# A change to a kernel

A Trainium2 kernel in raw Bass. Each change is traced through the code before it is run; then its result is given, and at the end why.

## The inputs

From the reference program:

~~~python
kernel_name = 'mk_vit_tower_d2_tok_img256_r4_5aeefe'
~~~

The reference program's inputs, by name, type and shape:

~~~text
x: float32 [128, 1, 84, 84]
L0_tok_weight: float32 [1600, 64]
L0_tok_bias: float32 [64]
L0_attn_Wq: float32 [64, 64]
L0_attn_Wk: float32 [64, 64]
L0_attn_Wv: float32 [64, 64]
L0_ffn_hl_w: float32 [4, 16, 64]
L0_ffn_hl_b: float32 [4, 16]
L0_ffn_wq: float32 [4, 4, 16, 16]
L0_ffn_wk: float32 [4, 16, 16]
L0_ffn_wv: float32 [4, 16, 16]
L0_ffn_gate_w: float32 [4, 4, 64]
L0_ffn_gate_b: float32 [4, 4]
L0_ffn_ln_g: float32 [16]
L0_ffn_ln_b: float32 [16]
L0_ffn_fc1_w: float32 [16, 16]
L0_ffn_fc1_b: float32 [16]
L0_ffn_fc2_w: float32 [16, 16]
L0_ffn_fc2_b: float32 [16]
L0_ffn_fnorm_g: float32 [16]
L0_ffn_fnorm_b: float32 [16]
L0_ffn_fgate_w: float32 [4, 64]
L1_attn_Wq: float32 [64, 64]
L1_attn_bq: float32 [64]
L1_attn_Wk: float32 [64, 64]
L1_attn_bk: float32 [64]
L1_attn_Wv: float32 [64, 64]
L1_attn_bv: float32 [64]
L1_attn_Wo: float32 [64, 64]
L1_attn_bo: float32 [64]
L1_ffn_W1: float32 [64, 256]
L1_ffn_b1: float32 [256]
L1_ffn_Wg: float32 [256, 8]
L1_ffn_bg: float32 [8]
L1_ffn_Wd: float32 [8, 256, 64]
L1_ffn_bd: float32 [8, 64]
~~~

## The kernel

This version passes the check below. Parts that the changes do not touch are left out, as marked.

~~~python
import concourse.bass as bass
from concourse import mybir
from contextlib import ExitStack
B, S, D = 128, 5, 64
PH, PW, SW = 64, 25, 12
PAIRS = (SW * (S - 1) + PW + 1) // 2
STEPS = SW // 2
NH, DH, NE = 4, 16, 4
NC = NE * NH
HID, E = 256, 8
KC = HID // 128
EPS, EPS_FFN = 1e-5, 1e-8
S0 = 3
S1 = S - S0
WARM_GATES = 42
WN = E * D + E
VW = 2 * D + NH
FW = VW + NE * NC
HALF = E // 2 * D
WA_N = E + HALF
POOL_TOKENS, ACT_TOKEN, DVE_TOKEN = (0, 2), 3, 1
XCHUNKS = [(7, 9), (9, 12), (12, 18), (18, 24), (24, 30), (30, PAIRS), (0, 4), (4, 7)]
W_LAST = 2 * 2 * D
W_AT = [W_LAST + D, 0, 2 * D] + [W_LAST + D + 2 * D * (j - 2) for j in range(3, STEPS)]
WSPLIT = W_LAST
def table(*entries):
    at, found = 0, {}
    for name, count in entries:
        found[name] = (at, count)
        at += count
    return found, at
TOKB, N_TOKB = table(("tok_b", S * D), ("ones", 128))
WA, N_WA = table(("q", D), ("k", D), ("v", D), ("centre", D))
WB, N_WB = table(("hl_t", D + 1), ("hl", D), ("centre", D), ("mean", NH), ("bd_vt", D), ("bd_g", NE * NC), ("bd_q", NE * D),
                 ("bd_k", D), ("fc1", D), ("fc2", D), ("ln_g", 1), ("ln_b", 1), ("fn_g", 1), ("fn_b", 1),
                 ("fg_block", NH * NH), ("fg_t", NH))
WC, N_WC = table(("q", D), ("k", D), ("bk", 1), ("bq", 1), ("v", D), ("bv", 1), ("o_t", D), ("bo", D),
                 ("ones", 128), ("w1", HID))
ROWS, N_ROWS = table(("gate_b", NC), ("bg", E), ("first", E), ("ln_g", D), ("ln_b", D),
                     ("fn_g", D), ("fn_b", D))
def vit_tower_kernel(nc: bass.Bass, x: bass.AP, w_tok: bass.AP, tokb: bass.AP, ident_in: bass.AP, wa: bass.AP,
# ... lines 42 to 44 left out
    ALU = mybir.AluOpType
    ACT = mybir.ActivationFunctionType
    X = mybir.AxisListType.X
    ctx = ExitStack()
    with ctx:
        def sb(name, shape, dt=fp32):
            return ctx.enter_context(nc.sbuf_tensor(name, shape, dt))
        def sem(name):
            return ctx.enter_context(nc.semaphore(name))
        x_sb = sb("x_sb", [128, PAIRS, B])
        wt_sb = sb("wt_sb", [128, D + STEPS * 2 * D])
        tokb_sb = sb("tokb_sb", [1, N_TOKB])
        ident = sb("ident", [128, 128])
        wa_sb = sb("wa_sb", [D, N_WA])
        wb_sb = sb("wb_sb", [D + 1, N_WB])
# ... lines 60 to 78 left out
        hb = sb("hb", [B, S, D])
        st = sb("st", [B, S, 6])
# ... lines 81 to 91 left out
        v_sb = sb("v_sb", [B, S, D])
        ab_sb = sb("ab_sb", [B, S, 2])
        prod = sb("prod", [B, S, S, D])
        pvp = sb("pvp", [B, S, S, D])
# ... lines 96 to 99 left out
        att = sb("att", [B, S0, D])
# ... lines 101 to 166 left out
        psum = ctx.enter_context(nc.psum_tensor("psum", [128, 8, 512], fp32))
        bank = [psum[:, i, :] for i in range(8)]
        def part(tile, tab, name, n=None):
            a, c = tab[name]
            return tile[0:n, a:a + c] if n else tile[:, a:a + c]
        wt_in = [sem("wt_in0"), sem("wt_in1")]
        x_in = [sem(f"x_in{m}") for m in range(len(XCHUNKS))]
        tokb_in = sem("tokb_in")
        ident_in_s = sem("ident_in_s")
        wa_in = sem("wa_in")
        wb_in = sem("wb_in")
        wc_in = sem("wc_in")
        rows_in = sem("rows_in")
        onehot_in = sem("onehot_in")
        bd_in = sem("bd_in")
        gate_rows_in = sem("gate_rows_in")
        wd_in = sem("wd_in")
        idle_ready = sem("idle_ready")
        tok_done = sem("tok_done")
        h_ready = sem("h_ready")
        h_hi_mm = sem("h_hi_mm")
        h_hi = sem("h_hi")
        var_ready = sem("var_ready")
        rstd_ready = sem("rstd_ready")
        xa_lo = sem("xa_lo")
        xa_hi = sem("xa_hi")
        turned_lo = sem("turned_lo")
        turned_hi = sem("turned_hi")
        aT_lo = sem("aT_lo")
        aT_hi = sem("aT_hi")
        prep_mm = sem("prep_mm")
        prep_cp = sem("prep_cp")
        qv_hi_mm = sem("qv_hi_mm")
        qv_lo_mm = sem("qv_lo_mm")
        prod_lo = sem("prod_lo")
        q_hi_ready = sem("q_hi_ready")
        v_ready = sem("v_ready")
        v_ab = sem("v_ab")
        sprod_hi = sem("sprod_hi")
        hb_ready = sem("hb_ready")
        p_ready = sem("p_ready")
        pvp_hi = sem("pvp_hi")
        sc_ready = sem("sc_ready")
        exp_ready = sem("exp_ready")
        sxv_mm = sem("sxv_mm")
        fq_mm = sem("fq_mm")
        sxv_act = sem("sxv_act")
        sxv_dve = sem("sxv_dve")
        fq_ready = sem("fq_ready")
        fprod_ready = sem("fprod_ready")
        pads_ready = sem("pads_ready")
        pads_mm = sem("pads_mm")
        resid_mm = sem("resid_mm")
        resid_ready = sem("resid_ready")
# ... lines 221 to 257 left out
        dve_step = sem("dve_step")
# ... lines 259 to 262 left out
        def over(ap, n, at):
            shape = list(ap.shape)
            return ap.unsqueeze(at).broadcast_to(shape[:at] + [n] + shape[at:])
        LO, HI = slice(0, S0), slice(S0, S)
        def gate_products(engine, s):
            n = (s + 1) * NE
            return engine.tensor_tensor(gprod[s][:, 0:n, :].rearrange("b k (f h) -> b k f h", h=NH),
                                        gt[:, 0:s + 1, :].rearrange("b t (e f h) -> b (t e) f h", e=NE, h=NH),
                                        over(fp[:, s, 0:s + 1, :].rearrange("b t (e h) -> b (t e) h", h=NH), NE, 2),
                                        ALU.mult)
        def mixed_products(engine, t):
            return engine.tensor_tensor(mixp[:, t, t:S, :].rearrange("b s (n d) -> b s n d", n=NH),
                                        over(sxv[:, t, D:2 * D].rearrange("b (n d) -> b n d", n=NH), S - t, 1),
                                        over(pc[:, t:S, t, :], DH, 3), ALU.mult)
        @block.sync
        def _(sp):
            def load_x(m):
                a, b = XCHUNKS[m]
                sp.dma_start(x_sb[:, a:b, :], x[:, a:b, :]).then_inc(x_in[m], 16)
# ... lines 282 to 287 left out
            for m in range(3, len(XCHUNKS)):
                load_x(m)
            sp.dma_start(ident[:, :], ident_in).then_inc(ident_in_s, 16)
            sp.dma_start(wb_sb[:, :], wb).then_inc(wb_in, 16)
            sp.dma_start(wc_sb[:, :], wc).then_inc(wc_in, 16)
# ... lines 293 to 296 left out
            sp.dma_start(wd_sb[:, :, :], wd).then_inc(wd_in, 16)
            for i, (a, b) in enumerate(((0, S - 1), (S - 1, S))):
                sp.wait_ge(fin_ready, i + 1)
                sp.dma_start(out[:, a:b, :], fin[:, a:b, :]).then_inc(out_done[i], 16)
# ... lines 301 to 303 left out
        def _(pool):
            G = nc.gpsimd
            MUL = ALU.mult
            pool.dma_start(tokb_sb[:, :], tokb).then_inc(tokb_in, 16)
            def attention(k, src):
                pool.wait_ge(h_ready, 2 * k - 1)
                pool.wait_ge(q_hi_ready, k)
                for s in range(S1):
                    last = G.tensor_tensor(prod[:, S0 + s, :, :], over(q_hi[:, s, :], S, 1), src[:, :, :], MUL)
                last.then_inc(sprod_hi, 1)
                if k == 2:
                    G.tensor_tensor(hb[:, :, :], h[:, :, :], over(a1_c[:, 1:1 + D], S, 1), ALU.add).then_inc(hb_ready, 1)
                pool.wait_ge(v_ready, k)
                pool.wait_ge(p_ready, k)
                for s in range(S0, S):
                    last = G.tensor_tensor(pvp[:, s, :, :], v_sb[:, :, :], over(p[:, s, :], D, 2), MUL)
                last.then_inc(pvp_hi, 1)
            attention(1, h)
            pool.wait_ge(rows_in, 16)
            for s in range(S):
                last = G.tensor_copy(gprod[s][:, (s + 1) * NE, :], part(rows_sb, ROWS, "gate_b"))
            last.then_inc(gate_b_ready, 1)
            pool.wait_ge(sxv_act, 2)
            pool.wait_ge(sxv_dve, 1)
            for i, s in enumerate((4, 3)):
                n = s + 1
                pool.wait_ge(fq_ready, i + 1)
                G.tensor_tensor(fprod[s][:, :, :].rearrange("b t (e c) -> b t e c", e=NE),
                                over(fq_hi[:, s - S0, :].rearrange("b (e c) -> b e c", e=NE), n, 1),
# ... lines 333 to 345 left out
            G.tensor_tensor(fo[:, :, :], xh[:, :, :].rearrange("b (s n) d -> b s (n d)", n=NH),
                            over(part(rows_sb, ROWS, "fn_b"), S, 1), ALU.add).then_inc(fo_ready, 1)
            attention(2, h)
            pool.wait_ge(wsel_ready, 1)
            pool.wait_ge(y_first_in, 1)
            for half in range(2):
                if half == 1:
                    pool.wait_ge(y_second_in, 1)
                e = slice(half * E // 2, (half + 1) * E // 2)
                for i, s in enumerate(POOL_TOKENS):
                    G.tensor_tensor(yprod[:, s, e, :], y_sb[:, i, half, :].rearrange("b (e c) -> b e c", c=D),
                                    over(wsel[:, s, e], D, 2), MUL).then_inc(yprod_pool, 1)
        @block.tensor
        def _(pe):
            def mm(o, lhsT, rhs, start=True, stop=True, **k):
                return nc.tensor.matmul(o, lhsT, rhs, start=start, stop=stop, **k)
            def keep_warm(n, spare=7):
                for _ in range(n):
                    mm(bank[spare][:, :], idle[:, :], idle[:, 0:1].broadcast_to([128, 512]))
            def turn(k, src, wait_lo, n_lo, wait_hi, n_hi, hi_first=False):
                for lo in ((False, True) if hi_first else (True, False)):
                    pe.wait_ge(*((wait_lo, n_lo) if lo else (wait_hi, n_hi)))
                    for s in range(S)[LO if lo else HI]:
                        o = bank[1][0:D, s * B:(s + 1) * B] if lo else bank[2][0:D, (s - S0) * B:(s - S0 + 1) * B]
                        last = nc.tensor.transpose(o, src[:, s, :], ident[:, :])
                    last.then_inc(turned_lo if lo else turned_hi, 1)
            def attention(k, w, extra):
                n = 2 * D + extra
                pe.wait_ge(aT_hi, [0, 1, 5][k])
                for s in range(S0, S):
                    last = mm(bank[4][:, (s - S0) * n:(s - S0 + 1) * n], aT[0:D, s, :], w[:, 0:n])
                last.then_inc(qv_hi_mm, 1)
                pe.wait_ge(aT_lo, [0, 1, 5][k])
                for s in range(S0):
                    last = mm(bank[3][:, s * n:(s + 1) * n], aT[0:D, s, :], w[:, 0:n])
                last.then_inc(qv_lo_mm, 1)
            def attended_hi(k, residual):
                hi = bank[2][:, 0:S1 * D]
                mm(hi, ident[:, :], residual[:, HI, :], stop=False)
                pe.wait_ge(pvp_hi, k)
                for t in range(S):
                    last = mm(hi, ident[:, :], pvp[:, HI, t, :], start=False, stop=(t == S - 1))
                last.then_inc(h_hi_mm, 1)
            pe.wait_ge(idle_ready, 1)
            keep_warm(7)
            h_ps = bank[0]
            centre = part(wa_sb, WA, "centre")
            pe.wait_ge(wt_in[0], 16)
            order = [q for a, b in XCHUNKS for q in range(a, b)]
            chunk = {a: m for m, (a, _) in enumerate(XCHUNKS)}
            for i, q in enumerate(order):
                m, j = divmod(q, STEPS)
                if q in chunk:
                    pe.wait_ge(x_in[chunk[q]], 16)
                if i == 2:
                    pe.wait_ge(wt_in[1], 16)
                lo = m - 2 if j == 0 else m - 1
                w0 = W_LAST if j == 0 else W_AT[j]
                if lo < 0:
                    w0 -= lo * D
                    lo = 0
                hi = min(m, S - 1)
                last = mm(h_ps[:, lo * D:(hi + 1) * D], x_sb[:, q, :], wt_sb[:, w0:w0 + (hi + 1 - lo) * D],
                          start=(i == 0), stop=(i == PAIRS - 1), skip_group_check=True)
                if i == 17:
                    pe.wait_ge(tokb_in, 16)
                    mm(h_ps[:, 0:S * D], part(tokb_sb, TOKB, "ones"), part(tokb_sb, TOKB, "tok_b"), start=False,
                       stop=False, skip_group_check=True)
                if i == 18:
                    pe.wait_ge(wa_in, 16)
# ... lines 416 to 434 left out
            pe.wait_ge(ident_in_s, 16)
            turn(1, h, h_ready, 1, h_ready, 1, hi_first=True)
            keep_warm(2)
            pe.wait_ge(prep_cp, 3)
            attention(1, a0_w, 0)
            pe.wait_ge(prep_cp, 4)
            n = FW - D + NE * D
# ... lines 442 to 451 left out
            mm(bank[0][:, 193:193 + D], part(wc_sb, WC, "bv", D).broadcast_to([D, B]), part(wc_sb, WC, "o_t", D),
               stop=False)
            mm(bank[0][:, 193:193 + D], part(wc_sb, WC, "ones", 1), part(wc_sb, WC, "bo", 1), start=False)
            mm(bank[0][:, 300:300 + NH], part(wb_sb, WB, "fn_b", D).broadcast_to([D, B]),
               part(wb_sb, WB, "fg_t", D)).then_inc(prep_mm, 1)
            keep_warm(2)
            pe.wait_ge(prep_cp, 6)
            mm(bank[0][0:D, 0:D], a1_t1[:, :], centre)
            mm(bank[0][0:D, D:2 * D + 2], centre, a1_y[:, :]).then_inc(prep_mm, 1)
            keep_warm(4)
            pe.wait_ge(prep_cp, 7)
            mm(bank[0][0:D, 0:D], a1_u[:, :], centre).then_inc(prep_mm, 1)
            keep_warm(6)
            attended_hi(1, h)
            keep_warm(10)
            turn(2, xa, xa_lo, 1, xa_hi, 1)
            keep_warm(1)
            pe.wait_ge(prep_cp, 5)
            pe.wait_ge(aT_lo, 2)
            for s in range(S):
                if s == S0:
                    pe.wait_ge(aT_hi, 2)
                last = mm(bank[3 + s // 2][:, (s % 2) * FW:(s % 2 + 1) * FW], aT[:, s, :], wf[:, 0:FW])
                if s in (1, 3, 4):
                    last.then_inc(sxv_mm, 1)
            for s, o in ((4, bank[6][:, 0:NE * D]), (0, bank[0][:, 0:NE * D]), (1, bank[0][:, NE * D:2 * NE * D]),
# ... lines 478 to 488 left out
            for n in range(NH):
                last = mm(y_ps[:, :, n * DH:(n + 1) * DH], onehot_sb[:, n, :], sxc[:, :, n * DH:(n + 1) * DH],
                          start=(n == 0), stop=False, skip_group_check=True)
            last.then_inc(resid_mm, 1)
            keep_warm(10)
            pe.wait_ge(pads_ready, 1)
            mm(bank[4][0:1, 0:1], pads[:, :], ones_col[:, :]).then_inc(pads_mm, 1)
            keep_warm(WARM_GATES)
            pe.wait_ge(resid_ready, 1)
            for t, ready, n in ((0, mixp_dve, 1), (2, mixp_pool, 1), (1, mixp_dve, 2), (3, mixp_pool, 2), (4, mixp_pool, 3)):
                pe.wait_ge(ready, n)
                last = mm(bank[5][:, t * D:S * D], ident[:, :], mixp[:, t, t:S, :], start=False, stop=(t == 4),
                          skip_group_check=True)
            last.then_inc(y_mm, 1)
            keep_warm(9)
            xh_s = xh[:, :, :].rearrange("b (s n) d -> b s (n d)", n=NH)
            turn(3, xh_s, xa_lo, 2, xa_hi, 2)
            keep_warm(1)
            fc1, fc2 = part(wb_sb, WB, "fc1"), part(wb_sb, WB, "fc2")
            pe.wait_ge(aT_lo, 3)
            mm(bank[3][0:D, 0:S0 * B], fc1, aT[:, LO, :]).then_inc(fc1_ready, 1)
            pe.wait_ge(aT_hi, 3)
            mm(bank[4][0:D, 0:S1 * B], fc1, aT[:, HI, :]).then_inc(fc1_ready, 1)
            pe.wait_ge(f1_ready, 1)
            for rows, bk in ((LO, 5), (HI, 6)):
                mm(bank[bk][:, 0:(rows.stop - rows.start) * D], ident[:, :], f1[:, rows, :], stop=False,
                   skip_group_check=True)
            for i, (rows, bk) in enumerate(((LO, 5), (HI, 6))):
                pe.wait_ge(hT_ready, i + 1)
                for j, s in enumerate(range(S)[rows]):
                    last = mm(bank[bk][:, j * D:(j + 1) * D], hT[:, s, :], fc2, start=False, skip_group_check=True)
                last.then_inc(fc2_ready, 1)
            keep_warm(4)
            yc_s = yc[:, :, :].rearrange("b (s n) d -> b s (n d)", n=NH)
            turn(4, yc_s, yc_ready, 1, yc_ready, 2)
            keep_warm(1)
            pe.wait_ge(aT_lo, 4)
            for s in range(S):
                if s == S0:
                    pe.wait_ge(aT_hi, 4)
                last = mm(bank[0][:, s * NC:(s + 1) * NC], aT[0:D, s, :], fgw[:, :])
            last.then_inc(fgl_mm, 1)
            keep_warm(14)
            turn(5, h, h_ready, 3, h_ready, 3, hi_first=True)
            keep_warm(2)
            attention(2, a1_w, 2)
            keep_warm(26)
            pe.wait_ge(hb_ready, 1)
            attended_hi(2, hb)
            keep_warm(2)
            pe.wait_ge(h_ready, 4)
            pe.wait_ge(h_hi, 2)
            mm(bank[7][:, 0:S * D], ident[:, :], h[:, :, :], stop=False)
            keep_warm(5, spare=0)
            turn(6, xa, xa_lo, 3, xa_hi, 3)
            keep_warm(1, spare=0)
            w1 = WC["w1"][0]
            pe.wait_ge(aT_lo, 6)
            for c in range(KC):
                mm(bank[3 + c][:, 0:S0 * B], wc_sb[:, w1 + c * 128:w1 + (c + 1) * 128], aT[:, LO, :]).then_inc(w1_ready, 1)
            pe.wait_ge(aT_hi, 6)
            for c in range(KC):
                mm(bank[5 + c][:, 0:S1 * B], wc_sb[:, w1 + c * 128:w1 + (c + 1) * 128], aT[:, HI, :]).then_inc(w1_ready, 1)
            pe.wait_ge(wd_in, 16)
            def output(o, s, a, b, start=True):
                for c in range(KC):
                    last = mm(o, gT[:, c, s, :], wd_sb[:, c, a:b], start=(start and c == 0), stop=(c == KC - 1),
                              skip_group_check=not start)
                return last
            for s in range(S):
                if s in (0, S0):
                    pe.wait_ge(gT_ready, 2 if s == 0 else 4)
                output(bank[1 + s][:, 0:WA_N], s, 0, WA_N).then_inc(y_first, 1)
            output(bank[6][:, 0:HALF], DVE_TOKEN, WA_N, WN).then_inc(y_dve, 1)
            for i, s in enumerate(POOL_TOKENS):
                last = output(bank[0][:, i * HALF:(i + 1) * HALF], s, WA_N, WN)
            last.then_inc(y_pool, 1)
# ... lines 566 to 569 left out
            turned_w = bank[1 + POOL_TOKENS[-1]][0:S * E, WA_N:WA_N + B]
            nc.tensor.transpose(turned_w, wsel[:, :, :].rearrange("b s e -> b (s e)"), ident[:, :]).then_inc(wsel_turned, 1)
            pe.wait_ge(yprod_act, 1)
            output(bank[1 + ACT_TOKEN][:, 0:HALF], ACT_TOKEN, WA_N, WN).then_inc(y_act, 1)
            output(bank[7][:, S * D:(S + 1) * D], S - 1, WN - D, WN, start=False)
            pe.wait_ge(wselT_ready, 1)
            pe.wait_ge(bd_in, 16)
            mm(bank[7][:, 0:S * D], wselT[:, :], bd_sb[:, :], start=False).then_inc(y_last, 1)
        @block.scalar
        def _(act):
            A = nc.scalar
            steps = [0]
            def inverse_std(k, out_, tmp, var, scale, eps):
                act.wait_ge(var_ready, k)
                A.activation(tmp, var, ACT.Ln, bias=eps[:, :], scale=scale).then_inc(act_step, 1)
                steps[0] += 1
                act.wait_ge(act_step, steps[0])
                A.activation(out_, tmp, ACT.Exp, scale=-0.5).then_inc(rstd_ready, 1)
            def evacuate(lo, k, g=None, b=None):
                act.wait_ge(turned_lo if lo else turned_hi, k)
                n = S0 if lo else S1
                src = bank[1 if lo else 2][0:D, 0:n * B].rearrange("d (s b) -> d s b", b=B)
                dst = aT[0:D, LO if lo else HI, :]
                if g is None:
                    A.copy(dst, src).then_inc(aT_lo if lo else aT_hi, 1)
                else:
                    A.activation(dst, src, ACT.Identity, scale=g, bias=b).then_inc(aT_lo if lo else aT_hi, 1)
            def exponent(k, out_, in_, scale=1.0):
                act.wait_ge(sc_ready, k)
                A.activation(out_, in_, ACT.Exp, scale=scale).then_inc(exp_ready, 1)
            def attention(k, k_var, extra):
                evacuate(False, [0, 1, 5][k])
                evacuate(True, [0, 1, 5][k])
                n = 2 * D + extra
                hi = bank[4][:, 0:S1 * n].rearrange("b (s c) -> b s c", c=n)
                lo = bank[3][:, 0:S0 * n].rearrange("b (s c) -> b s c", c=n)
                act.wait_ge(qv_hi_mm, k)
                A.copy(q_hi[:, :, :], hi[:, :, 0:D]).then_inc(q_hi_ready, 1)
                if k == 1:
                    A.preload_act_table_set("natural_log_exp_and_others")
                inverse_std(k_var, rstd[:, :], lnv[:, :], ag[:, :, 1], 1.0, c_eps)
                act.wait_ge(rstd_ready, k_var)
                for s in range(S0, S):
                    A.activation(v_sb[:, s, :], hi[:, s - S0, D:2 * D], ACT.Copy, scale=rstd[:, s:s + 1])
                if extra:
                    A.copy(ab_sb[:, HI, :], hi[:, :, 2 * D:n])
                act.wait_ge(prod_lo, k)
                if extra:
                    A.copy(ab_sb[:, LO, :], lo[:, :, 2 * D:n]).then_inc(v_ab, 1)
                for s in range(S0):
                    last = A.activation(v_sb[:, s, :], lo[:, s, D:2 * D], ACT.Copy, scale=rstd[:, s:s + 1])
                last.then_inc(v_ready, 1)
            def take_hi(k):
                act.wait_ge(h_hi_mm, k)
                A.copy(h[:, HI, :], bank[2][:, 0:S1 * D].rearrange("b (s d) -> b s d", d=D)).then_inc(h_hi, 1)
            A.preload_act_table_set("gelu_and_others")
            act.wait_ge(prep_mm, 1)
            A.copy(a0_t1[:, :], bank[3][0:D, 0:D]).then_inc(prep_cp, 1)
            act.wait_ge(prep_mm, 2)
            A.copy(a0_u[:, :], bank[3][0:D, 0:D]).then_inc(prep_cp, 1)
            act.wait_ge(prep_mm, 3)
            A.copy(a0_w[:, :], bank[3][0:D, 0:2 * D]).then_inc(prep_cp, 1)
            act.wait_ge(tok_done, 1)
            A.activation(h[:, :, :], bank[0][:, 0:S * D].rearrange("b (s d) -> b s d", d=D), ACT.Gelu).then_inc(h_ready, 1)
            act.wait_ge(prep_mm, 4)
            A.copy(f_r[:, :], bank[6][0:D, 0:FW - D + NE * D]).then_inc(prep_cp, 1)
            attention(1, 1, 0)
            act.wait_ge(prep_mm, 5)
            A.copy(wf[:, D:], bank[6][0:D + 1, 0:FW + NE * D])
# ... lines 639 to 695 left out
            for c in range(KC):
                act.wait_ge(w1_ready, 1 + c)
                A.activation(gT[:, c, LO, :], bank[3 + c][:, 0:S0 * B].rearrange("p (s b) -> p s b", b=B),
                             ACT.Gelu).then_inc(gT_ready, 1)
            for c in range(KC):
                act.wait_ge(w1_ready, 3 + c)
                A.activation(gT[:, c, HI, :], bank[5 + c][:, 0:S1 * B].rearrange("p (s b) -> p s b", b=B),
                             ACT.Gelu).then_inc(gT_ready, 1)
            act.wait_ge(gT_ready, 4)
            A.preload_act_table_set("natural_log_exp_and_others")
            for i, s in enumerate(POOL_TOKENS):
                act.wait_ge(y_first, s + 1)
                last = A.copy(y_sb[:, i, 0, :], bank[1 + s][:, E:WA_N])
            last.then_inc(y_first_in, 1)
            exponent(7, me[:, :, :], mt[:, :, :])
            def weigh(first, src):
                for e in range(E // 2):
                    last = A.activation(yprod[:, ACT_TOKEN, first + e, :], src[:, e * D:(e + 1) * D], ACT.Copy,
                                        scale=wsel[:, ACT_TOKEN, first + e:first + e + 1])
                return last
            act.wait_ge(wsel_ready, 1)
            weigh(0, bank[1 + ACT_TOKEN][:, E:WA_N]).then_inc(yprod_act, 1)
# ... lines 718 to 724 left out
        def _(dve):
            V = nc.vector
            MUL, ADD, SUB = ALU.mult, ALU.add, ALU.subtract
            steps = [0]
            def step(ins):
                steps[0] += 1
                ins.then_inc(dve_step, 1)
                return steps[0]
            def done(n):
                dve.wait_ge(dve_step, n)
            def link(ins):
                done(step(ins))
            V.memset(idle[:, :], 0.0).then_inc(idle_ready, 1)
            V.memset(aT[D:D + 1, :, :], 1.0)
            V.memset(hT[D:D + 1, :, :], 1.0)
            V.memset(fs[:, :, :, :], -1e30)
            V.memset(ones_col[:, :], 1.0)
            V.memset(c_eps[:, :], EPS)
            link(V.memset(c_epsf[:, :], EPS_FFN))
            def statistics(k_var, k_hi=0):
                for s in range(S):
                    if k_hi and s == S0:
                        dve.wait_ge(h_hi, k_hi)
                    last = V.bn_stats(st[:, s, :], h[:, s, :])
                link(last)
                for s in range(S):
                    last = V.bn_aggr(ag[:, s, :], st[:, s, :])
                last.then_inc(var_ready, 1)
                dve.wait_ge(var_ready, k_var)
            def normalise(k_var, k_hi):
                statistics(k_var, k_hi)
                link(V.tensor_tensor(xc[:, :, :], h[:, :, :], over(ag[:, :, 0], D, 2), SUB))
                dve.wait_ge(rstd_ready, k_var)
                V.tensor_tensor(xa[:, LO, :], xc[:, LO, :], over(rstd[:, LO], D, 2), MUL).then_inc(xa_lo, 1)
                V.tensor_tensor(xa[:, HI, :], xc[:, HI, :], over(rstd[:, HI], D, 2), MUL).then_inc(xa_hi, 1)
            def evacuate(lo, k):
                dve.wait_ge(turned_lo if lo else turned_hi, k)
                n = S0 if lo else S1
                V.tensor_copy(aT[0:D, LO if lo else HI, :],
                              bank[1 if lo else 2][0:D, 0:n * B].rearrange("d (s b) -> d s b", b=B)
                              ).then_inc(aT_lo if lo else aT_hi, 1)
            def attention(k, k_var, k_exp, residual):
                statistics(k_var)
                dve.wait_ge(qv_lo_mm, k)
                n = 2 * D if k == 1 else 2 * D + 2
                V.tensor_tensor(prod[:, LO, :, :],
                                over(bank[3][:, 0:S0 * n].rearrange("b (s c) -> b s c", c=n)[:, :, 0:D], S, 2),
                                over(h[:, :, :], S0, 1), MUL).then_inc(prod_lo, 1)
                dve.wait_ge(prod_lo, k)
                n_lo = step(V.tensor_reduce(sc[:, LO, :], prod[:, LO, :, :], X, ADD))
                dve.wait_ge(rstd_ready, k_var)
                n_rr = step(V.tensor_tensor(rr[:, :, :], over(rstd[:, :], S, 2), over(rstd[:, :], S, 1), MUL))
                if k == 2:
                    dve.wait_ge(v_ab, 1)
                    n = step(V.tensor_tensor(ab[:, :], ab_sb[:, :, 0], rstd[:, :], MUL))
                    n2 = step(V.tensor_tensor(ab2[:, :], ab_sb[:, :, 1], rstd[:, :], MUL))
                    done(n)
                    link(V.tensor_scalar(ab[:, :], ab[:, :], a1_c[:, 0:1], None, ADD))
                    n_rr = step(V.tensor_tensor(abst[:, :, :], over(ab[:, :], S, 2), over(ab2[:, :], S, 1), ADD))
                dve.wait_ge(sprod_hi, k)
                link(V.tensor_reduce(sc[:, HI, :], prod[:, HI, :, :], X, ADD))
                link(V.tensor_tensor(sc[:, :, :], sc[:, :, :], rr[:, :, :], MUL))
                if k == 2:
                    link(V.tensor_tensor(sc[:, :, :], sc[:, :, :], abst[:, :, :], ADD))
                link(V.tensor_reduce(mx[:, :], sc[:, :, :], X, ALU.max))
                V.tensor_tensor(sc[:, :, :], sc[:, :, :], over(mx[:, :], S, 2), SUB).then_inc(sc_ready, 1)
                dve.wait_ge(exp_ready, k_exp)
                link(V.tensor_reduce(sm[:, :], p[:, :, :], X, ADD))
                link(V.reciprocal(sm[:, :], sm[:, :]))
                scale = float(D) ** -0.5 if k == 1 else 1.0
                V.scalar_tensor_tensor(p[:, :, :], p[:, :, :], scale, over(sm[:, :], S, 2), MUL, MUL).then_inc(p_ready, 1)
                dve.wait_ge(p_ready, k)
                dve.wait_ge(v_ready, k)
                link(V.tensor_tensor(pvp[:, LO, :, :], over(v_sb[:, :, :], S0, 1), over(p[:, LO, :], D, 3), MUL))
                link(V.tensor_reduce(att[:, :, :], pvp[:, LO, :, :].rearrange("b s t d -> b s d t"), X, ADD))
                if k == 2:
                    dve.wait_ge(hb_ready, 1)
                return V.tensor_tensor(h[:, LO, :], residual[:, LO, :], att[:, :, :], ADD)
            dve.wait_ge(h_ready, 1)
            attention(1, 1, 1, h).then_inc(h_ready, 1)
            dve.wait_ge(h_ready, 2)
            normalise(2, 1)
            evacuate(False, 2)
            dve.wait_ge(sxv_mm, 1)
            V.tensor_copy(sxv[:, 0:2, :], bank[3][:, 0:2 * FW].rearrange("b (s c) -> b s c", c=FW)[:, :, 0:VW]
                          ).then_inc(sxv_dve, 1)
            dve.wait_ge(sxv_dve, 1)
            q4 = {0: bank[0][:, 0:NE * D], 1: bank[0][:, NE * D:2 * NE * D], 2: bank[2][:, 0:NE * D]}
            order = {0: 3, 1: 3, 2: 5}
            n_prod = {}
            for s in range(S0):
                dve.wait_ge(fq_mm, order[s])
# ... lines 817 to 822 left out
            def score_sums(s):
                return V.tensor_reduce(fs[:, s, 0:s + 1, :].rearrange("b t c -> b (t c)"),
                                       fprod[s][:, :, :].rearrange("b t (c d) -> b (t c) d", d=DH), X, ADD)
            blocks = ((LO, S0), (HI, S))
            def by_key(t, g):
                return t[:, blocks[g][0], 0:blocks[g][1], :].rearrange("b s t c -> b s c t")
            def key_max(g):
                return V.tensor_reduce(fm[:, blocks[g][0], :], by_key(fs, g), X, ALU.max)
            def less_max(g):
                rows, n = blocks[g]
                V.tensor_tensor(fs[:, rows, 0:n, :], fs[:, rows, 0:n, :], over(fm[:, rows, :], n, 2), SUB
                                ).then_inc(sc_ready, 1)
            def key_sum(g):
                return V.tensor_reduce(fr[:, blocks[g][0], :], by_key(fp, g), X, ADD)
            def inverse(g):
                return V.reciprocal(fr[:, blocks[g][0], :], fr[:, blocks[g][0], :])
            def normal(g):
                rows, n = blocks[g]
                return V.tensor_tensor(fp[:, rows, 0:n, :], fp[:, rows, 0:n, :], over(fr[:, rows, :], n, 2), MUL)
            def gate_sums(s):
                return V.tensor_reduce(lg[:, s, :], gprod[s][:, :, :].rearrange("b k c -> b c k"), X, ADD)
            for s in range(S0):
                done(n_prod[s])
                last = score_sums(s)
            link(last)
            n_max = step(key_max(0))
            dve.wait_ge(fprod_ready, 1)
# ... lines 850 to 893 left out
            def fix(ins):
                fixes[0] += 1
                ins.then_inc(fix_step, 1)
                dve.wait_ge(fix_step, fixes[0])
# ... lines 898 to 920 left out
            def by_gate(t):
                return t[:, :, :].rearrange("b s (e h) -> b s e h", h=NH)
# ... lines 923 to 975 left out
            for i, (rows, bk) in enumerate(((LO, 3), (HI, 4))):
                if i == 1:
                    dve.wait_ge(aT_hi, 3)
                    n_m1T.append(step(V.tensor_scalar(m1T[:, HI, :], aT[0:D, HI, :], 0.0, None, ALU.not_equal)))
                dve.wait_ge(fc1_ready, i + 1)
                done(n_m1T[i])
# ... lines 982 to 985 left out
            done(n_m1)
            for i, (rows, bk) in enumerate(((LO, 5), (HI, 6))):
                dve.wait_ge(fc2_ready, i + 1)
                n = rows.stop - rows.start
                n_y.append(step(V.tensor_tensor(y_s[:, rows, :], bank[bk][:, 0:n * D].rearrange("b (s d) -> b s d", s=n),
                                                m1[:, rows, :], MUL)))
            n_s1, n_sq = [], []
            for i, g in enumerate(halves):
                done(n_y[i])
                n_s1.append(step(V.tensor_reduce(s1[:, g], y[:, g, :], X, ADD)))
            for i, g in enumerate(halves):
                done(n_s1[i])
                V.scalar_tensor_tensor(yc[:, g, :], over(s1[:, g], DH, 2), -1.0 / DH, y[:, g, :], MUL, ADD
                                       ).then_inc(yc_ready, 1)
            for i, g in enumerate(halves):
                dve.wait_ge(yc_ready, i + 1)
                n_sq.append(step(V.tensor_tensor(sq[:, g, :], yc[:, g, :], yc[:, g, :], MUL)))
            for i, g in enumerate(halves):
                done(n_sq[i])
                last = V.tensor_reduce(s2[:, g], sq[:, g, :], X, ADD)
# ... lines 1006 to 1013 left out
            done(n_fgp)
            link(V.tensor_reduce(fg[:, :, :], fgp[:, :, :, :], X, ADD))
            link(V.tensor_reduce(fgm[:, :], fg[:, :, :], X, ALU.max))
            V.tensor_tensor(fg[:, :, :], fg[:, :, :], over(fgm[:, :], NH, 2), SUB).then_inc(sc_ready, 1)
            dve.wait_ge(exp_ready, 5)
            link(V.tensor_reduce(fgr[:, :], fge[:, :, :], X, ADD))
            link(V.reciprocal(fgr[:, :], fgr[:, :]))
            link(V.tensor_tensor(fge[:, :, :], fge[:, :, :], over(fgr[:, :], NH, 2), MUL))
            dve.wait_ge(fo_ready, 1)
            fo3 = fo[:, :, :].rearrange("b s (n d) -> b (s n) d", n=NH)
            link(V.tensor_tensor(yc[:, :, :], fo3, over(fge[:, :, :].rearrange("b s n -> b (s n)"), DH, 2), MUL))
            V.tensor_tensor(h[:, :, :], h[:, :, :], yc[:, :, :].rearrange("b (s n) d -> b s (n d)", n=NH), ADD
                            ).then_inc(h_ready, 1)
            dve.wait_ge(h_ready, 3)
            attention(2, 5, 6, hb).then_inc(h_ready, 1)
            dve.wait_ge(h_ready, 4)
            normalise(6, 2)
            evacuate(True, 6)
            dve.wait_ge(y_first, S)
            dve.wait_ge(y_first_in, 1)
            V.tensor_tensor(ml[:, :, :], psum[:, 1:1 + S, 0:E], over(part(rows_sb, ROWS, "bg"), S, 1), ADD
                            ).then_inc(ml_ready, 1)
            dve.wait_ge(ml_ready, 1)
            link(V.tensor_reduce(mlm[:, :], ml[:, :, :], X, ALU.max))
            V.tensor_tensor(mt[:, :, :], ml[:, :, :], over(mlm[:, :], E, 2), SUB).then_inc(sc_ready, 1)
            dve.wait_ge(sc_ready, 7)
            n_code = step(V.scalar_tensor_tensor(mt2[:, :, :], mt[:, :, :], 0.0, over(part(rows_sb, ROWS, "first"), S, 1),
# ... lines 1041 to 1051 left out
            dve.wait_ge(wsel_ready, 1)
            def weigh(s, first, n, src):
                return step(V.tensor_tensor(yprod[:, s, first:first + n, :], src.rearrange("b (e c) -> b e c", e=n),
                                            over(wsel[:, s, first:first + n], D, 2), MUL))
            def expert_sums(s):
                return step(V.tensor_reduce(ysum[:, s, :], yprod[:, s, :, :].rearrange("b e c -> b c e"), X, ADD))
            base = bank[7][:, 0:S * D].rearrange("b (s d) -> b s d", s=S)
            weigh(DVE_TOKEN, 0, E // 2, bank[1 + DVE_TOKEN][:, E:WA_N])
# ... lines 1060 to 1079 left out
def kernel(**inputs):
# ... lines 1081 to 1096 left out
    def heads(w):
        m = np.zeros((NH, w.shape[1], NH, w.shape[2]), f)
        for n in range(NH):
            m[n, :, n, :] = w[n]
        return m.reshape(NH * w.shape[1], NH * w.shape[2])
    def same(w):
        return heads(np.broadcast_to(w, (NH, DH, DH)))
    def row(a, b):
        return np.concatenate([a, b.reshape(1, -1)], axis=0)
    def pack(tab, n, rows, **blocks):
        a = np.zeros((rows, n), f)
        for name, block in blocks.items():
            block = block if block.ndim == 2 else block.reshape(-1, 1)
            a[:block.shape[0], tab[name][0]:tab[name][0] + block.shape[1]] = block
        return a
    def all_rows(v):
        return np.broadcast_to(v.reshape(1, -1), (128, v.size))
    tokb = pack(TOKB, N_TOKB, 1, tok_b=np.tile(i["L0_tok_bias"], S)[None], ones=np.ones((1, 128), f))
    wa = pack(WA, N_WA, D, q=i["L0_attn_Wq"], k=i["L0_attn_Wk"], v=i["L0_attn_Wv"].T,
              centre=(np.eye(D) - 1.0 / D).astype(f))
    hl, hb = i["L0_ffn_hl_w"].reshape(D, D), i["L0_ffn_hl_b"].reshape(-1)
# ... lines 1118 to 1127 left out
    wb = pack(WB, N_WB, D + 1, hl_t=np.concatenate([hl, hb[:, None]], axis=1), hl=row(hl.T, hb),
# ... lines 1129 to 1132 left out
              fc1=row(same(i["L0_ffn_fc1_w"].T), np.tile(i["L0_ffn_fc1_b"], NH)),
              fc2=row(same(i["L0_ffn_fc2_w"].T), np.tile(i["L0_ffn_fc2_b"], NH)),
              ln_g=np.tile(i["L0_ffn_ln_g"], NH), ln_b=np.tile(i["L0_ffn_ln_b"], NH),
              fn_g=np.tile(i["L0_ffn_fnorm_g"], NH), fn_b=np.tile(i["L0_ffn_fnorm_b"], NH),
# ... lines 1137 to 1140 left out
    rows = pack(ROWS, N_ROWS, 128, gate_b=all_rows(i["L0_ffn_gate_b"].T), bg=all_rows(i["L1_ffn_bg"]),
                first=all_rows(np.arange(E, 0, -1, dtype=f)),
                ln_g=all_rows(np.tile(i["L0_ffn_ln_g"], NH)), ln_b=all_rows(np.tile(i["L0_ffn_ln_b"], NH)),
                fn_g=all_rows(np.tile(i["L0_ffn_fnorm_g"], NH)), fn_b=all_rows(np.tile(i["L0_ffn_fnorm_b"], NH)))
# ... lines 1145 to 1152 left out
    for name, a in (("x", x), ("w_tok", tok), ("tokb", tokb), ("ident", np.eye(128, dtype=f)), ("wa", wa), ("wb", wb),
# ... lines 1154 to 1156 left out
        args.append(nc.dram_tensor(f"in_{name}", a.shape, _mybir.dt.from_np(a.dtype), kind="ExternalInput").ap())
    args.append(nc.dram_tensor("out_0", (B, S, D), _mybir.dt.from_np(np.dtype(f)), kind="ExternalOutput").ap())
# ... lines 1159 to 1162 left out
~~~

## The check

Each version is built for the chip and then run in the instruction-level simulator with its race detector on. The run must end, and the outputs must be finite and agree with the reference within bounds. A version can fail by a data race, a semaphore race, a deadlock, NaN or inf, wrong values, a read of memory that it has not written, or a refusal by the build. The simulator fills memory that was never written with NaN and refuses most reads of bytes that still belong to an earlier tile.

## Change 1, to the kernel above

~~~diff
--- before.py
+++ after.py
@@ -12,6 +12,7 @@
 EPS, EPS_FFN = 1e-5, 1e-8
 S0 = 3
 S1 = S - S0
+KEYS = (slice(0, S0), slice(S0, S))
 WARM_GATES = 42
 WN = E * D + E
 VW = 2 * D + NH
@@ -184,6 +185,7 @@
         idle_ready = sem("idle_ready")
         tok_done = sem("tok_done")
         h_ready = sem("h_ready")
+        h_lo_mm = sem("h_lo_mm")
         h_hi_mm = sem("h_hi_mm")
         h_hi = sem("h_hi")
         var_ready = sem("var_ready")
@@ -205,6 +207,7 @@
         sprod_hi = sem("sprod_hi")
         hb_ready = sem("hb_ready")
         p_ready = sem("p_ready")
+        pvp_lo = sem("pvp_lo")
         pvp_hi = sem("pvp_hi")
         sc_ready = sem("sc_ready")
         exp_ready = sem("exp_ready")
@@ -315,9 +318,9 @@
                     G.tensor_tensor(hb[:, :, :], h[:, :, :], over(a1_c[:, 1:1 + D], S, 1), ALU.add).then_inc(hb_ready, 1)
                 pool.wait_ge(v_ready, k)
                 pool.wait_ge(p_ready, k)
-                for s in range(S0, S):
-                    last = G.tensor_tensor(pvp[:, s, :, :], v_sb[:, :, :], over(p[:, s, :], D, 2), MUL)
-                last.then_inc(pvp_hi, 1)
+                for keys in KEYS:
+                    G.tensor_tensor(pvp[:, HI, keys, :], over(v_sb[:, keys, :], S1, 1), over(p[:, HI, keys], D, 3), MUL
+                                    ).then_inc(pvp_hi, 1)
             attention(1, h)
             pool.wait_ge(rows_in, 16)
             for s in range(S):
@@ -379,12 +382,18 @@
                 for s in range(S0):
                     last = mm(bank[3][:, s * n:(s + 1) * n], aT[0:D, s, :], w[:, 0:n])
                 last.then_inc(qv_lo_mm, 1)
-            def attended_hi(k, residual):
-                hi = bank[2][:, 0:S1 * D]
+            def attended(k, residual):
+                lo, hi = bank[1][:, 0:S0 * D], bank[2][:, 0:S1 * D]
+                mm(lo, ident[:, :], residual[:, LO, :], stop=False)
                 mm(hi, ident[:, :], residual[:, HI, :], stop=False)
-                pe.wait_ge(pvp_hi, k)
-                for t in range(S):
-                    last = mm(hi, ident[:, :], pvp[:, HI, t, :], start=False, stop=(t == S - 1))
+                pe.wait_ge(pvp_lo, k)
+                for t in range(S)[KEYS[1]]:
+                    last = mm(lo, ident[:, :], pvp[:, LO, t, :], start=False, stop=(t == S - 1))
+                last.then_inc(h_lo_mm, 1)
+                for i, keys in enumerate(KEYS):
+                    pe.wait_ge(pvp_hi, 2 * k - 1 + i)
+                    for t in range(S)[keys]:
+                        last = mm(hi, ident[:, :], pvp[:, HI, t, :], start=False, stop=(t == S - 1))
                 last.then_inc(h_hi_mm, 1)
             pe.wait_ge(idle_ready, 1)
             keep_warm(7)
@@ -461,8 +470,8 @@
             keep_warm(4)
             pe.wait_ge(prep_cp, 7)
             mm(bank[0][0:D, 0:D], a1_u[:, :], centre).then_inc(prep_mm, 1)
-            keep_warm(6)
-            attended_hi(1, h)
+            keep_warm(1)
+            attended(1, h)
             keep_warm(10)
             turn(2, xa, xa_lo, 1, xa_hi, 1)
             keep_warm(1)
@@ -532,9 +541,9 @@
             turn(5, h, h_ready, 3, h_ready, 3, hi_first=True)
             keep_warm(2)
             attention(2, a1_w, 2)
-            keep_warm(26)
+            keep_warm(22)
             pe.wait_ge(hb_ready, 1)
-            attended_hi(2, hb)
+            attended(2, hb)
             keep_warm(2)
             pe.wait_ge(h_ready, 4)
             pe.wait_ge(h_hi, 2)
@@ -743,9 +752,12 @@
             link(V.memset(c_epsf[:, :], EPS_FFN))
             def statistics(k_var, k_hi=0):
                 for s in range(S):
-                    if k_hi and s == S0:
-                        dve.wait_ge(h_hi, k_hi)
-                    last = V.bn_stats(st[:, s, :], h[:, s, :])
+                    src = h[:, s, :]
+                    if k_hi and s >= S0:
+                        if s == S0:
+                            dve.wait_ge(h_hi_mm, k_hi)
+                        src = bank[2][:, (s - S0) * D:(s - S0 + 1) * D]
+                    last = V.bn_stats(st[:, s, :], src)
                 link(last)
                 for s in range(S):
                     last = V.bn_aggr(ag[:, s, :], st[:, s, :])
@@ -753,6 +765,7 @@
                 dve.wait_ge(var_ready, k_var)
             def normalise(k_var, k_hi):
                 statistics(k_var, k_hi)
+                dve.wait_ge(h_hi, k_hi)
                 link(V.tensor_tensor(xc[:, :, :], h[:, :, :], over(ag[:, :, 0], D, 2), SUB))
                 dve.wait_ge(rstd_ready, k_var)
                 V.tensor_tensor(xa[:, LO, :], xc[:, LO, :], over(rstd[:, LO], D, 2), MUL).then_inc(xa_lo, 1)
@@ -763,7 +776,7 @@
                 V.tensor_copy(aT[0:D, LO if lo else HI, :],
                               bank[1 if lo else 2][0:D, 0:n * B].rearrange("d (s b) -> d s b", b=B)
                               ).then_inc(aT_lo if lo else aT_hi, 1)
-            def attention(k, k_var, k_exp, residual):
+            def attention(k, k_var, k_exp):
                 statistics(k_var)
                 dve.wait_ge(qv_lo_mm, k)
                 n = 2 * D if k == 1 else 2 * D + 2
@@ -795,13 +808,16 @@
                 V.scalar_tensor_tensor(p[:, :, :], p[:, :, :], scale, over(sm[:, :], S, 2), MUL, MUL).then_inc(p_ready, 1)
                 dve.wait_ge(p_ready, k)
                 dve.wait_ge(v_ready, k)
-                link(V.tensor_tensor(pvp[:, LO, :, :], over(v_sb[:, :, :], S0, 1), over(p[:, LO, :], D, 3), MUL))
-                link(V.tensor_reduce(att[:, :, :], pvp[:, LO, :, :].rearrange("b s t d -> b s d t"), X, ADD))
-                if k == 2:
-                    dve.wait_ge(hb_ready, 1)
-                return V.tensor_tensor(h[:, LO, :], residual[:, LO, :], att[:, :, :], ADD)
+                V.tensor_tensor(pvp[:, LO, KEYS[1], :], over(v_sb[:, KEYS[1], :], S0, 1), over(p[:, LO, KEYS[1]], D, 3),
+                                MUL).then_inc(pvp_lo, 1)
+                link(V.tensor_tensor(pvp[:, LO, KEYS[0], :], over(v_sb[:, KEYS[0], :], S0, 1),
+                                     over(p[:, LO, KEYS[0]], D, 3), MUL))
+                link(V.tensor_reduce(att[:, :, :], pvp[:, LO, KEYS[0], :].rearrange("b s t d -> b s d t"), X, ADD))
+                dve.wait_ge(h_lo_mm, k)
+                return V.tensor_tensor(h[:, LO, :], bank[1][:, 0:S0 * D].rearrange("b (s d) -> b s d", d=D),
+                                       att[:, :, :], ADD)
             dve.wait_ge(h_ready, 1)
-            attention(1, 1, 1, h).then_inc(h_ready, 1)
+            attention(1, 1, 1).then_inc(h_ready, 1)
             dve.wait_ge(h_ready, 2)
             normalise(2, 1)
             evacuate(False, 2)
@@ -1025,7 +1041,7 @@
             V.tensor_tensor(h[:, :, :], h[:, :, :], yc[:, :, :].rearrange("b (s n) d -> b s (n d)", n=NH), ADD
                             ).then_inc(h_ready, 1)
             dve.wait_ge(h_ready, 3)
-            attention(2, 5, 6, hb).then_inc(h_ready, 1)
+            attention(2, 5, 6).then_inc(h_ready, 1)
             dve.wait_ge(h_ready, 4)
             normalise(6, 2)
             evacuate(True, 6)
~~~

### Trace

1. The diff, hunk by hunk.
   - `KEYS` = (0:3, 3:5) is added as a module constant.
   - Semaphores `h_lo_mm` and `pvp_lo` are added.
   - Pool `attention`: the two per-query products become two per-key-block products on `pvp[:, HI, keys, :]`, each incrementing `pvp_hi`.
   - PE `attended`: a low group in bank 1 columns 0:192, a high group in bank 2 columns 0:128, with waits on `pvp_lo` and `pvp_hi`.
   - PE warm counts: 6 to 1 and 26 to 22, both on the spare bank 7.
   - DVE `statistics`: for rows 3 and 4, when `k_hi` is set, the source becomes bank 2 and the wait becomes `h_hi_mm`.
   - DVE `normalise`: `dve.wait_ge(h_hi, k_hi)` is moved after the statistics.
   - DVE `attention`: the low product is split over keys, the sum covers keys 0 to 2, and the addition reads bank 1. The `hb_ready` wait and the `residual` parameter go, and both calls are changed.

2. Pool shapes and counts. For keys 0:3, `pvp[:, HI, keys, :]` is [128,2,3,64]. `over(v_sb[:, keys, :], S1, 1)` has the same shape, and so does `over(p[:, HI, keys], D, 3)`. For 3:5 all three are [128,2,2,64]. Every operand is in SBUF, which GpSimd may use.
   `pvp_hi` ends at 2 after k=1 and 4 after k=2. PE waits for 1, 2 and then 3, 4, from `2 * k - 1 + i`. One Pool queue makes all the increments, and the page on PSUM calls GpSimd's queue strict FIFO. The numbers agree.

3. Does the new low group overwrite bank 1 before its earlier data is taken? For k=1, `turn(1, ...)` fills `bank[1][0:D, 0:384]`. ACT's `evacuate(True, 1)` increments `aT_lo`, and PE's `attention` has `pe.wait_ge(aT_lo, [0, 1, 5][k])` before its low matmuls, ahead of `attended(1, h)`. For k=2 the same line waits for 5. Bank 2 has the matching `aT_hi` wait. The old data is out of both banks before the first `start=True`.

4. Accumulation groups. The low group starts in bank 1 and the high group in bank 2, so neither start clears the other's written bits. Low: residual, then t=3 and t=4, with stop at 4. High: residual, t=0,1,2, then t=3,4, again stopping at 4. DVE supplies keys 0 to 2 of the low rows through `att`. The sum is residual + keys 3,4 + keys 0..2, so every key is counted once.

5. Can PE read `pvp` LO too early, or DVE overwrite it too early? The product over keys 3:5 carries `pvp_lo`, and PE waits for k. In the second pass DVE writes the block again; the first pass's PE reads finished before `h_lo_mm` 1, on which DVE waited. The product over keys 0:3 is linked before its reduction, and the reduction is linked before the addition. Closed by `dve.wait_ge(h_lo_mm, k)` together with the two links.

6. The removed `dve.wait_ge(hb_ready, 1)`. In pass 2 PE has `pe.wait_ge(hb_ready, 1)` before `attended(2, hb)`, and DVE's write of `h[:, LO]` follows `h_lo_mm` 2. So the Pool's read of `h` into `hb` comes before the write through PE. In pass 1 PE's residual reads of `h` precede the low matmul that increments `h_lo_mm`. TensorE matmuls complete in program order, so the overwrite is safe too.

7. Is there a cycle? `pvp_lo` needs `p_ready` and `v_ready`; neither depends on `attended`. PE then raises `h_lo_mm`, DVE finishes, and the high part needs only the Pool. `normalise` waits on `h_hi_mm`, then on `h_hi` from ACT's `take_hi`. The calls of `take_hi` are in lines left out; the old `statistics` already relied on `h_hi` 1 and 2. No cycle appears.

8. DVE's addition reads bank 1 and SBUF `att`: one PSUM tensor input, which is legal. Meanwhile PE works on bank 2 and the spare bank 7. Bank 1 is next written by `turn(2, xa, xa_lo, ...)`, whose wait is met by DVE after this read. Ordered.

9. The new `bn_stats` source. It is `bank[2][:, 0:64]` for s=3 and `bank[2][:, 64:128]` for s=4, fp32, one PSUM input, all 128 partitions. The values equal what ACT copies into `h[:, HI, :]`. PE has finished them, because the last high matmul carries `h_hi_mm`. So the data is right, and PE against DVE is ordered.

10. Who else uses bank 2 at that time? `take_hi` reads: `act.wait_ge(h_hi_mm, k)` followed by `A.copy(h[:, HI, :], bank[2][:, 0:S1 * D]...)`. DVE now has `dve.wait_ge(h_hi_mm, k_hi)` followed by two reads of bank 2. With k=1 both engines are released by the same increment to 1, with k=2 by the one to 2. Does anything order the ACT copy and the DVE reads? DVE's `h_hi` wait now comes after `statistics`, so the copy need not be finished before `bn_stats`. ACT's copy waits for nothing that DVE does after its bank 2 reads: `var_ready` is incremented later, and nothing between the wait and the copy mentions it. Neither direction has an edge.

11. Do two reads count? The Trainium skill's page on PSUM says that two engines on one bank and quadrant at once collide, reads against reads included, ScalarE with VectorE among the measured pairs, and readers mostly get wrong data. Both accesses cover all four quadrants of bank 2, and even the same columns. Previously `dve.wait_ge(h_hi, k_hi)` came first and the DVE read SBUF only.

12. Other places in the file respect this. `act.wait_ge(prod_lo, k)` stands before ACT's reads of bank 3, which DVE also reads for `prod`. `dve.wait_ge(y_first_in, 1)` stands before DVE reads banks that ACT copies from. Those waits separate reader from reader where no write calls for it.

13. Timing. DVE first does three `bn_stats` on `h` LO, yet it can also reach the wait before the Pool's products are done; then both engines start directly after `h_hi_mm`. If DVE arrives late, the copy may be over, but no semaphore says so. A detector that goes by ordering sees the pair either way.

14. Later writes of bank 2: `turn(2)`'s high half waits for `xa_hi`, after DVE's statistics and its `h_hi` wait. That side is closed, so only the pair in step 10 stays open.

15. Weighing. Shapes, counts, accumulation and values hold, and no deadlock was found. The unordered ACT and DVE reads of bank 2 after `h_hi_mm` are the one fault, first met at k=1. The forecast is a PSUM bank conflict reported as a data race; the remaining doubt is whether the check treats two reads of one bank as a conflict.

Verdict before the run: it fails with a data race (chance of passing: 15 in 100).

### Result

The version failed with a data race.

~~~text
PsumBankConflict: PSUM bank conflict (core 0): Activation READ(psum) and the earlier DVE READ(psum) both use PSUM bank 2, partitions 0-31, and nothing orders them: the earlier instruction is DVE instruction #36 and engine Activation is only synchronized with DVE instructions through #28.
Prior Instruction I-755 : DVE BNStats out=[dt.float32@st_set+24:[[30, 128], [1, 6]]] in=[dt.float32@psum_set+1088:[[4096, 128], [1, 64]]]  update:S[dve_step]++1
Current Instruction I-585 : ACT TensorCopy wait:S[h_hi_mm]>=1 out=[dt.float32@h_set+192:[[320, 128], [1, 128]]] in=[dt.float32@psum_set+1024:[[4096, 128], [1, 128]]]  update:S[h_hi]++1
~~~

## Trying a fix

Step 10 found it: ACT I-585 copies bank 2 after `h_hi_mm` 1, as DVE I-755 (#36), `bn_stats` for s=4, reads it; Activation knows DVE through #28. An edge is missing. `var_ready` 2 and 6 follow those reads, so `take_hi` can wait there, keeping PSUM statistics.

~~~diff
--- before.py
+++ after.py
@@ -631,4 +631,5 @@
             def take_hi(k):
                 act.wait_ge(h_hi_mm, k)
+                act.wait_ge(var_ready, [0, 2, 6][k])
                 A.copy(h[:, HI, :], bank[2][:, 0:S1 * D].rearrange("b (s d) -> b s d", d=D)).then_inc(h_hi, 1)
             A.preload_act_table_set("gelu_and_others")
~~~

Both `bn_stats` reads of bank 2 precede the linked `bn_aggr` that raises `var_ready`, so the copy follows them, and `h_hi` still guards `xc`. The statistics need only `h_ready` and `h_hi_mm`, neither of which waits for the copy, so no cycle appears. The counts 2 and 6 come from the two `normalise` calls. The left-out calls of `take_hi` likely use k=1 and k=2 there; that and a hidden second fault are the remaining risks. Chance of passing: 88 in 100.

The patched version passed the check.

The run confirms that ordering the ACT copy after both bank 2 reads removes the conflict; the patched version was not run on a chip. In the printed code `link(last)` holds the last `bn_stats`, not a `bn_aggr`; the last `bn_aggr`, issued after that link, raises `var_ready`, so the order that the forecast claimed holds. The patch cures the fault but adds more order than needed: the copy also waits for the five `bn_aggr` instructions, which read only SBUF. The overlap of copy and aggregation is given up, while the statistics still read PSUM directly. The forecast's calls of `take_hi` rest on left-out lines.

## Why change 1 failed

The deciding rule is on the Trainium skill's PSUM page: two engines on one bank and quadrant at once collide, two reads included. The checker reports such a pair when nothing orders it. Before the change `dve.wait_ge(h_hi, k_hi)` came first, and DVE read SBUF `h`.

On a chip, overlapping reads raise `PSUM_COLLISION` and mostly return wrong data by that page; whether these two overlap in time was not run.

The trace in hindsight. Steps 10 and 11 decided it and hold. The result settles the doubt left in step 15, since the checker does treat two reads of one bank as a conflict, and it bears out step 13's expectation that ordering alone counts. Step 7 rested partly on the left-out calls of `take_hi`; the patched version ended without a deadlock. The trace named no second fault, and the patched version showed none.

To carry over. When a change makes an engine read a PSUM bank directly instead of its SBUF copy, check that this read is ordered against the engine making the copy: on one bank and quadrant, reads by two engines that nothing orders can collide, and the check refuses them.
